# A change to a kernel

A Trainium2 kernel in raw Bass. Each change is traced through the code before it is run; then its result is given, and at the end why.

## The inputs

From the reference program:

~~~python
kernel_name = 'mk_decoder_postln_d2_seqx_r4_0fb831'
~~~

The reference program's inputs, by name, type and shape:

~~~text
x: float32 [8, 256, 256]
ctx_1024: float32 [8, 256, 256]
L0_attn_Wq: float32 [256, 256]
L0_attn_Wk: float32 [256, 256]
L0_attn_Wv: float32 [256, 256]
L0_attn_Wo: float32 [256, 256]
L0_attn_bo: float32 [256]
L0_attn_ln_g: float32 [256]
L0_attn_ln_b: float32 [256]
L0_attn_q_gamma: float32 [64]
L0_attn_k_gamma: float32 [64]
L0_xattn_wq_w: float32 [256, 1024]
L0_xattn_wq_b: float32 [1024]
L0_xattn_wk_w: float32 [256, 1024]
L0_xattn_wk_b: float32 [1024]
L0_xattn_wv_w: float32 [256, 1024]
L0_xattn_wv_b: float32 [1024]
L0_xattn_mk: float32 [1, 128, 1024]
L0_xattn_mv: float32 [1, 128, 1024]
L0_xattn_wo_w: float32 [1024, 256]
L0_xattn_wo_b: float32 [256]
L0_ffn_gamma: float32 [256]
L0_ffn_beta: float32 [256]
L0_ffn_Wr: float32 [256, 8]
L0_ffn_br: float32 [8]
L0_ffn_W1: float32 [8, 256, 1024]
L0_ffn_b1: float32 [8, 1024]
L0_ffn_W2: float32 [8, 1024, 256]
L0_ffn_b2: float32 [8, 256]
L1_attn_A_log: float32 [256, 16]
L1_attn_D: float32 [256]
L1_attn_dt_proj_w: float32 [256, 64]
L1_attn_dt_proj_b: float32 [256]
L1_attn_x_proj_w: float32 [64, 256]
L1_attn_B_proj_w: float32 [16, 256]
L1_attn_C_proj_w: float32 [16, 256]
L1_xattn_Wq: float32 [256, 256]
L1_xattn_bq: float32 [256]
L1_xattn_Wk: float32 [256, 256]
L1_xattn_bk: float32 [256]
L1_xattn_Wv: float32 [256, 256]
L1_xattn_bv: float32 [256]
L1_xattn_Wo: float32 [256, 256]
L1_xattn_bo: float32 [256]
L1_ffn_Wg: float32 [256, 8]
L1_ffn_Wu: float32 [8, 256, 512]
L1_ffn_Wd: float32 [8, 512, 256]
L1_ffn_W1: float32 [256, 512]
L1_ffn_W2: float32 [512, 256]
~~~

## The kernel

This version passes the check below. Parts that the changes do not touch are left out, as marked.

~~~python
import math
import concourse.bass as bass
from concourse import mybir
from contextlib import ExitStack
ALU = mybir.AluOpType
ACT = mybir.ActivationFunctionType
AX = mybir.AxisListType
TOP_K = 2
SLOTS = 256
LN_EPS = 1e-5
RMS_EPS = 1e-8
SCALE = 64 ** -0.5
DT_MIN, DT_MAX = 0.001, 0.1
def attention_layers(nc, sems, x_in, ctx_in, x, empty, logits, w):
    fp32, fp32r = mybir.dt.float32, mybir.dt.float32r
    B, S, D = x_in.shape
    HX, MEM = 16, w["mvx"].shape[0]
    P0, PX = 2, HX // 2
    ND, KD = S // 128, D // 128
# ... lines 20 to 23 left out
    NS = B * U0
    UNITS = NS + B * UX
    SELF_PAIRS = B * P0
# ... lines 27 to 30 left out
    with ctx:
# ... lines 32 to 49 left out
        wox = parts_of(region1, 0, (PX, D))
# ... lines 51 to 67 left out
        first_gb = after_wox(0, 2, D).rearrange("p (n d) -> p n d", n=2)
        first_rows = after_wox(2 * D, ND, D).rearrange("p (t d) -> p t d", t=ND)
# ... lines 70 to 93 left out
        st = {n: sb(f"st_{n}", [128, ND, 6]) for n in ("x", "x1", "xo", "first")}
        mv = {n: sb(f"mv_{n}", [128, ND, 2]) for n in ("x", "x1", "xo", "first")}
        root = {n: sb(f"root_{n}", [128, ND]) for n in ("x", "x1", "xo", "first")}
# ... lines 97 to 116 left out
        def put(v, kind, b, part=0, parts=1):
            if 0 <= b < B:
                JOBS_AT.setdefault(v, []).append((kind, b, part, parts))
        for t in range(-3, B + 3):
# ... lines 121 to 128 left out
        for i in range(-1, B + 1):
# ... lines 130 to 136 left out
            put(v + 27, "rT", i - 1)
# ... lines 138 to 143 left out
        NUMBER, BANK, BEFORE, HIGH, DONE_AT = {}, {}, {}, {}, {}
# ... lines 145 to 148 left out
        for v in range(FIRST, END):
            m = pair_at(v, V_LAG)
            for kind, b, part, parts in JOBS_AT.get(v, []) + ([("pv", m, 0, 1)] if m is not None else []):
# ... lines 152 to 163 left out
                if part == parts - 1 and kind != "pv":
                    NUMBER[kind, b] = len(NUMBER)
# ... lines 166 to 169 left out
        MOVE = {job: n for n, job in enumerate(MOVES)}
        LAST_IN_PT_BANK = max(b for kind, b in BANK if kind == "pv" and BANK[kind, b] == LAST_PT_BANK)
        CHUNKS = [("wo0", 0, 2)] + [("wk", c, 5 + 3 * c) for c in range(4)] + [("mk", c, 16 + 2 * c) for c in range(2)] \
            + [("wv", c, 20 + 3 * c) for c in range(4)] + [("wq", c, 34 + 3 * c) for c in range(4)] + [("wox", c, NS + 18 + 2 * c) for c in range(4)]
        CHUNK_AT = {v: (n, name, c) for n, (name, c, v) in enumerate(CHUNKS)}
        SPLIT_DONE = {name: n + 1 for n, (name, c, v) in enumerate(CHUNKS)}
        staged = {"wqkv": pT[:].rearrange("p a b c s -> p (a b c s)")[:, 0:KD * 3 * D].rearrange("p (k n) -> p k n", k=KD),
                  "wo0": stage[:, 0:KD * D].rearrange("p (k n) -> p k n", k=KD), "mk": stage[:].rearrange("p (k n) -> p k n", k=PX),
                  "wk": vx[:, 0:KD, :], "wv": vx[:, 0:KD, :], "wq": vx[:, 0:KD, :],
                  "wox": scratch[:, ND * 2 * D:ND * 2 * D + PX * D].rearrange("p (k n) -> p k n", k=PX)}
        split = {"wo0": wo0, "wk": [t[:] for t in wk], "wv": [t[:] for t in wv], "wq": [t[:] for t in wq],
                 "mk": [k_stack[:, :, part, 0:MEM] for part in range(2)], "wox": wox}
        def chunk_of(name, c, a):
            if name == "wo0":
                return a
            if name in ("mk", "wox"):
# ... lines 186 to 189 left out
        first_loaded = sem("first_loaded"); first_gained = sem("first_gained"); first_ready = sem("first_ready"); first_stored = sem("first_stored"); rT_copied = sem("rT_copied"); rL_added = sem("rL_added")
        x_loaded = [sem(f"x_loaded{b}") for b in range(B)]; ctx_loaded = sem("ctx_loaded")
        w_loaded = {n: sem(f"w_loaded_{n}") for n in staged}
        qkv_high = sem("qkv_high"); qkv_low = sem("qkv_low"); w_scaled = sem("w_scaled"); w_high = sem("w_high"); w_low = sem("w_low")
        ln_stats = {n: sem(f"ln_stats_{n}") for n in st}; ln_var = {n: sem(f"ln_var_{n}") for n in st}
        ln_eps = {n: sem(f"ln_eps_{n}") for n in st}; ln_root = {n: sem(f"ln_root_{n}") for n in st}; ln_done = {n: sem(f"ln_done_{n}") for n in st}
        bo0_added = sem("bo0_added"); box_added = sem("box_added"); x1_sum = sem("x1_sum"); xo_sum = sem("xo_sum")
        job_raw = sem("job_raw"); high = sem("high")
# ... lines 198 to 203 left out
        def wait_drained(eng, job):
# ... lines 205 to 223 left out
            elif kind == "rT":
# ... lines 225 to 245 left out
        with nc.Block() as block:
            @block.sync
            def _(sp):
# ... lines 249 to 259 left out
                for b in range(3, B):
# ... lines 261 to 267 left out
                for n, free_after in (("mk", "wo0"), ("wv", "wk"), ("wq", "wv")):
                    if n == "wq":
                        sp.wait_ge(w_low, SPLIT_DONE["mk"])
# ... lines 271 to 273 left out
                    sp.wait_ge(w_low, SPLIT_DONE[free_after])
# ... lines 275 to 281 left out
                        for part in range(2):
                            if kind[0] == "k":
                                sp.dma_start(as_bytes(k_stack[half(part), p, h, 0:S]), src[half(h), part, :]).then_inc(done, 16)
                            else:
                                sp.dma_start(as_bytes(q_stack[(PX * b + p) % Q_SLOTS][half(part), h, :, :]), src[half(h), :, :]).then_inc(done, 16)
                for v in range(FIRST, END):
                    for kind, b in DONE_AT.get(v, []):
                        if (kind, b) == ("q4", 0):
                            sp.wait_ge(o_raw, SELF_PAIRS)
                            sp.dma_start(staged["wox"], w["wox"]).then_inc(w_loaded["wox"], 16)
                        if (kind, b) == ("k5", 1):
                            sp.wait_ge(w_low, SPLIT_DONE["wox"])
                            for dst, src in ((first_gb[:, 0, :], w["g0"].partition_broadcast(128)), (first_gb[:, 1, :], w["b0"].partition_broadcast(128)),
# ... lines 295 to 301 stand in the diff
                            move(kind, b)
                        elif kind == "ctxT" and b + 1 < B:
                            sp.wait_ge(job_raw, NUMBER[kind, b] + 1)
                            sp.dma_start(cx[:], token_rows(ctx_in, b + 1)).then_inc(ctx_loaded, 16)
                sp.wait_ge(s_zero, 1)
                for table in empty:
                    sp.dma_start(table[0:1, :], zero[:]).then_inc(s_filled, 16)
                sp.wait_ge(s_filled, 16 * len(empty))
                sp.wait_ge(first_stored, 16 * B)
            @block.gpsimd
            def _(pool):
                nc.gpsimd.memset(ident[:], 0.0).then_inc(s_gc, 1)
                nc.gpsimd.memset(minus_half[:], -0.5).then_inc(s_gc, 1)
                pool.wait_ge(s_gc, 2)
                nc.gpsimd.affine_select(out=ident[:], in_=ident[:], compare_op=ALU.not_equal, fill=1.0, base=0,
                                        pattern=[[-1, 128]], channel_multiplier=1).then_inc(s_gc, 1)
                nc.gpsimd.memset(zero[:], 0.0).then_inc(s_zero, 1)
                def norm(u):
                    pool.wait_ge(recip, u // 2 + 1)
                    n, r = keys_of(u), u % RING
                    nc.gpsimd.tensor_tensor(pexp[:, r, 0:n], pexp[:, r, 0:n], rsum[:, r:r + 1].to_broadcast([128, n]), ALU.mult).then_inc(normed, 1)
                def take_root(name, b):
                    pool.wait_ge(ln_var[name], b + 1)
                    nc.gpsimd.tensor_scalar(root[name][:], mv[name][:, :, 1], LN_EPS, None, ALU.add).then_inc(ln_eps[name], 1)
                    pool.wait_ge(ln_eps[name], b + 1)
                    nc.gpsimd.tensor_tensor(root[name][:], root[name][:], minus_half[:], ALU.pow).then_inc(ln_root[name], 1)
# ... lines 328 to 340 stand in the diff
                    t, r = v // U0, v % U0
                    if 0 <= v - N_LAG < UNITS:
                        norm(v - N_LAG)
                    if r == 1 and 0 <= t + 2 < B:
                        low_rows(t + 2)
                    if r == 4 and 0 <= t + 3 < B:
                        take_root("x", t + 3)
                    if r == 5 and 0 <= t - 2 < B:
                        take_root("x1", t - 2)
                    if r == 7 and 0 <= t + 3 < B:
                        pool.wait_ge(s_bo0, 16)
                        pool.wait_ge(ln_done["x"], t + 4)
                        add_bias(t + 3, bo0, bo0_added)
                    i, r = (v - NS) // UX, (v - NS) % UX
                    if r == 21 and 0 <= i + 1 < B:
                        pool.wait_ge(s_bias, 80)
                        pool.wait_ge(job_raw, NUMBER["x1T", i + 1] + 1)
                        add_bias(i + 1, box, box_added)
                    if r == 13 and 0 <= i - 1 < B:
# ... lines 360 to 367 stand in the diff
                        nc.gpsimd.tensor_tensor(chunk_of(name, c, split[name][1]), chunk_of(name, c, staged[name]),
                                                chunk_of(name, c, split[name][0]), ALU.subtract).then_inc(w_low, 1)
            @block.scalar
            def _(act):
                nc.scalar.preload_act_table_set("natural_log_exp_and_others")
                def job(kind, b):
                    act.wait_ge(job_raw, NUMBER[kind, b] + 1)
                    return ps[BANK[kind, b]]
                def drain(kind, b):
                    bank = job(kind, b)
                    if (kind, b) == ("qkT0", 0):
                        act.wait_ge(s_scaled, 1)
                    if kind == "xnT":
# ... lines 381 to 384 left out
                        for dst in (xnf, xT[0]):
                            for k in range(KD):
                                last = nc.scalar.activation(dst[:, k, :], bank[:, k * S:(k + 1) * S], ACT.Identity, bias=gb[:, 1, k:k + 1], scale=gb[:, 0, k:k + 1])
# ... lines 388 to 403 left out
                    elif kind == "rT":
                        if b >= 1:
                            act.wait_ge(job_raw, NUMBER["rL", b - 1] + 1)
                        nc.scalar.copy(first_T, by_kd(bank[:])).then_inc(rT_copied, 1)
                    else:
                        n, p, bias = MOVE[kind, b], int(kind[1]), bkx if kind[0] == "k" else bqx
                        if n >= MOVE_SLOTS:
                            wait_moved(act, n - MOVE_SLOTS)
                        nc.scalar.activation(move_slots[n % MOVE_SLOTS][:, 0, :].bitcast(fp32r), bank[:, 0:S], ACT.Identity, bias=bias[:, p:p + 1]).then_inc(high, 1)
                def exponentials(u):
# ... lines 414 to 417 left out
                    nc.scalar.activation(pexp[:, r, 0:n], ps_s[score_bank(u)][:, 0:n], ACT.Exp, bias=nmax[:, r:r + 1],
# ... lines 419 to 431 left out
                for v in range(FIRST, END):
# ... lines 433 to 436 left out
                    if r == 2 and 0 <= t + 1 < B:
# ... lines 438 to 457 left out
            def _(dve):
                def job(kind, b):
                    dve.wait_ge(job_raw, NUMBER[kind, b] + 1)
                    return ps[BANK[kind, b]]
                def first_reader(kind, b):
# ... lines 463 to 466 left out
                    elif kind == "rL":
                        nc.vector.tensor_tensor(logits[:, ND * b:ND * b + ND, :], bank[:, 0:ND * E].rearrange("p (t e) -> p t e", t=ND),
                                                first_br.unsqueeze(1).to_broadcast([128, ND, E]), ALU.add).then_inc(rL_added, 1)
# ... lines 470 to 476 left out
                def low_part(kind, b):
                    dve.wait_ge(high, HIGH[kind, b] + 1)
                    bank = ps[BANK[kind, b]]
                    if kind in ("qkT0", "qkT1"):
                        of = tok(int(kind[3]))
                        for n, dst in enumerate((qself, kself)):
                            last = nc.vector.scalar_tensor_tensor(dst[1][:, b % 2, :, of], bank[:, 256 * n:256 * n + 256].rearrange("p (m s) -> p m s", m=P0),
                                                                  qkg[:, n:n + 1], dst[0][:, b % 2, :, of], ALU.mult, ALU.subtract)
                        last.then_inc(qk_low, 1)
                    elif kind == "ctxT":
                        nc.vector.tensor_tensor(cT[1][:], by_kd(bank[:]), cT[0][:], ALU.subtract).then_inc(c_low, 1)
                    elif kind == "x1T":
                        nc.vector.tensor_tensor(xT[1][:], by_kd(bank[:]), xT[0][:], ALU.subtract).then_inc(x1_low, 1)
                    else:
                        slot, p = move_slots[MOVE[kind, b] % MOVE_SLOTS], int(kind[1])
                        bias, done = (bkx, k_low) if kind[0] == "k" else (bqx, q_low)
                        nc.vector.scalar_tensor_tensor(slot[:, 1, :].bitcast(fp32r), bank[:, 0:S], bias[:, p:p + 1], slot[:, 0, :], ALU.add, ALU.subtract).then_inc(done, 1)
                def norm_stats(name, b):
                    for s in range(ND):
                        last = nc.vector.bn_stats(st[name][:, s, :], x[:, ND * b + s, :])
                    last.then_inc(ln_stats[name], 1)
                def norm_aggr(name, b):
                    dve.wait_ge(ln_stats[name], b + 1)
                    for s in range(ND):
                        last = nc.vector.bn_aggr(mv[name][:, s, :], st[name][:, s, :])
                    last.then_inc(ln_var[name], 1)
                def normalise(name, b, dst):
                    dve.wait_ge(ln_root[name], b + 1)
# ... lines 505 to 510 stand in the diff
                def refine_root(b):
                    dve.wait_ge(rms_guess, b + 1)
                    nc.vector.tensor_tensor(rms_step[:], rms[:], rms_root[:], ALU.mult).then_inc(rms_moved, 1)
                    dve.wait_ge(rms_moved, b + 1)
                    nc.vector.scalar_tensor_tensor(rms_step[:], rms_step[:], -0.5, rms_root[:], ALU.mult, ALU.mult).then_inc(rms_stepped, 1)
                    dve.wait_ge(rms_stepped, b + 1)
                    nc.vector.scalar_tensor_tensor(rms_root[:], rms_step[:], 1.5, rms_root[:], ALU.add, ALU.mult).then_inc(rms_done, 1)
                def norm_qk(b, s):
                    dve.wait_ge(rms_done, b + 1)
                    bank = ps[BANK[f"qk{s}", b]]
                    nc.vector.tensor_tensor(sq[:, s, :].rearrange("p (h d) -> p h d", d=64), bank[:].rearrange("p (h d) -> p h d", d=64),
                                            rms_root[:, s * 8:s * 8 + 8].unsqueeze(2).to_broadcast([128, 8, 64]), ALU.mult).then_inc(qk_normed, 1)
                for v in range(FIRST, END):
# ... lines 524 to 533 left out
                    if m is not None:
                        dve.wait_ge(o_high, m + 1)
                        parts = [t_[:, m % P0, :] for t_ in oTs] if m < SELF_PAIRS else [t_[:, m % PX, :] for t_ in oT]
                        nc.vector.tensor_tensor(parts[1], ps[BANK["pv", m]][:, 0:S], parts[0], ALU.subtract).then_inc(o_split, 1)
                    if r in (0, 1) and 0 <= t + 1 < B:
# ... lines 539 to 542 left out
                    if r == 3 and 0 <= t + 1 < B:
                        refine_root(t + 1)
                    if r in (3, 4) and 0 <= t + 1 < B:
# ... lines 546 to 554 left out
                    if 0 <= t + 3 < B:
# ... lines 556 to 561 left out
                        if r == 6:
                            if b >= 1:
                                dve.wait_ge(job_raw, NUMBER["xnT", b - 1] + 1)
                            normalise("x", b, xn)
                    if 0 <= t - 2 < B:
# ... lines 567 to 572 left out
                        if r == 7:
                            normalise("x1", b, rows(b))
                    i, r = (v - NS) // UX - 1, (v - NS) % UX
                    if 0 <= i < B:
                        if r == 12:
                            dve.wait_ge(xo_sum, i + 1)
                            norm_stats("xo", i)
                        if r == 13:
                            norm_aggr("xo", i)
                        if r == 16:
                            normalise("xo", i, rows(i))
                        if r == 19:
                            dve.wait_ge(ln_done["xo"], i + 1)
# ... lines 586 to 598 stand in the diff
                    if v == -7:
                        dve.wait_ge(s_qkg, 32)
                        nc.vector.tensor_scalar(qkg[:, 0:1], qkg[:, 0:1], SCALE, None, ALU.mult).then_inc(s_scaled, 1)
                    if v == FIRST + 7:
                        dve.wait_ge(qkv_high, 1)
                        nc.vector.tensor_tensor(wqkv[1], staged["wqkv"], wqkv[0], ALU.subtract).then_inc(qkv_low, 1)
                dve.wait_ge(rL_added, B)
            @block.tensor
            def _(pe):
                both = lambda t, f: [f(t[0]), f(t[1])]
                def product(out, terms, start=True, stop=True):
                    n = 0
# ... lines 611 to 676 left out
                def run_job(kind, b, part, parts):
# ... lines 678 to 680 left out
                    if kind == "xnT":
                        pe.wait_ge(ln_done["x"], b + 1)
# ... lines 683 to 693 left out
                        pe.wait_ge(qk_normed, 2 * b + s + 1)
                        for k in range(4):
                            last = nc.tensor.transpose(bank[:, k * 128:k * 128 + 128], sq[:, s, k * 128:k * 128 + 128], ident[:])
                    elif kind == "oself":
                        pe.wait_ge(w_low, SPLIT_DONE["wo0"])
                        pe.wait_ge(o_split, P0 * b + P0)
                        for s in range(ND):
                            last = product(bank[:, s * D:s * D + D], [(both(oTs, lambda t: t[:, p, tok(s)]), both(wo0, lambda t: t[:, p, :])) for p in range(P0)])
                    elif kind == "ctxT":
                        pe.wait_ge(ctx_loaded, 16 * b + 16)
                        last = transposed(bank, cx)
                    elif kind == "x1T":
# ... lines 706 to 712 stand in the diff
                        for s in range(ND):
                            for k in range(KD):
                                last = nc.tensor.matmul(bank[:, s * E:s * E + E], first_T[:, k, tok(s)], first_wr[:, k, :], start=(k == 0), stop=(k == KD - 1))
                    elif kind == "ox":
                        pe.wait_ge(o_split, SELF_PAIRS + PX * b + part + 1)
                        pe.wait_ge(w_low, SPLIT_DONE["wox"])
                        for s in range(ND):
                            last = product(bank[:, s * D:s * D + D], [(both(oT, lambda t: t[:, part, tok(s)]), both(wox, lambda t: t[:, part, :]))],
                                           start=(part == 0 and s == 0), stop=(part == PX - 1 and s == ND - 1))
                    elif kind[0] == "k":
                        p = int(kind[1])
                        pe.wait_ge(w_low, SPLIT_DONE["wq"])
# ... lines 725 to 735 left out
                    if part == parts - 1:
                        last.then_inc(job_raw, 1)
# ... lines 738 to 751 left out
def moe_layer(nc, block, sems, name, x, x_out, ready, arrivals, carried, early_loads, prob, w_router, w_up, b_up, w_down, b_down, table, results, act, shared, renorm):
    fp32, fp32r, i32, u32 = mybir.dt.float32, mybir.dt.float32r, mybir.dt.int32, mybir.dt.uint32
    D = x.shape[2]
# ... lines 755 to 757 left out
    KD, FT, TT = D // 128, F // 128, T // 128
# ... lines 759 to 770 left out
    assert X_STEP > FT - 1 - AHEAD and (shared or 3 < FT - AHEAD)
    GROUP = 4
    GROUPS = TT // GROUP
    ENDS = (0, 2, 5, TT // 2, TT // 2 + 3, TT - 2, TT)
    PARTS = [slice(a, b) for a, b in zip(ENDS, ENDS[1:])]
    LAST = len(PARTS) - 1
    SUMMED_ON_PE = {n: range(part.start, part.stop - 1) for n, part in enumerate(PARTS)}
    BANK_OF_PART = {0: (7, 0), LAST: (7, 1), **{n: (n - 1, 0) for n in range(1, LAST)}}
    PAIRS = 2 * TT
    routed = lambda j: j >= TILES_SHARED
    parts_of = lambda j: 2 if not routed(j) or ORDER[j - TILES_SHARED] < DOUBLES else 1
    columns = lambda j: 128 * parts_of(j)
    half_at = lambda j: 2 * ORDER[j - TILES_SHARED] if parts_of(j) == 2 else DOUBLES + ORDER[j - TILES_SHARED]
# ... lines 784 to 790 stand in the diff
    def rows_at(j, ft):
        if shared and ft == 0 and j + 1 in (TILES_SHARED, TILES_SHARED + 1):
            return j + 1
        if ft == X_STEP and j + 2 < TILES and not (shared and j + 2 in (TILES_SHARED, TILES_SHARED + 1)):
            return j + 2
        if not shared and (j, ft) == (0, 3):
            return 1
        return None
    RING = 4
    FIRST_SINGLE = (TILES - SINGLES) * FT
    assert parts_of(TILES - SINGLES) == 1 and parts_of(TILES - SINGLES - 1) == 2
    W_BUFS = 3 if shared else 2
    X_BUFS = 3 if shared else 2
    W_SETS = 3 if shared else 2
    LOOK = W_SETS - 1
    Y_BUFS, B_BUFS = 4, 4
# ... lines 807 to 811 left out
    with ctx:
# ... lines 813 to 827 left out
        mv = sb("mv", [128, TT, 2])
# ... lines 829 to 869 left out
        if arrivals is None:
            w1 = [carried["up"]] + [sb(f"w1_{b}", [128, KD, F])[:] for b in range(1, W_BUFS)]
            w2 = [carried["down"]] + [sb(f"w2_{b}", [128, FT, D])[:] for b in range(1, W_BUFS)]
        else:
            arrived_rows, arrived_parts, arrived_sems = arrivals
            weight_bufs = arrived_rows[:].rearrange("p t n d -> p (t n d)")
            w1 = [weight_bufs[:, b * KD * F:(b + 1) * KD * F].rearrange("p (k f) -> p k f", k=KD) for b in range(W_BUFS)]
            w2 = [weight_bufs[:, (W_BUFS + b) * KD * F:(W_BUFS + b + 1) * KD * F].rearrange("p (f d) -> p f d", f=FT) for b in range(W_BUFS)]
# ... lines 878 to 914 left out
        def arrived(n):
            return w1[n % W_BUFS], w2[n % W_BUFS]
        def loads_to(n):
            return 16 * (n // W_BUFS + (n % W_BUFS > 0 or not shared))
# ... lines 919 to 923 left out
        def low_ready(eng, n, c):
            eng.wait_ge(w_low_dve if on_dve(n, c) else w_low_pool, lows_to(n, c, on_dve(n, c)))
# ... lines 926 to 930 left out
        def make_low(op, n, c, done):
            wb = n % W_SETS
            op(chunk(c, (w1s[wb][1], w2s[wb][1])), chunk(c, arrived(n)),
               chunk(c, (w1s[wb][0], w2s[wb][0])), ALU.subtract).then_inc(done, 1)
# ... lines 935 to 945 left out
        up_loaded = [sem(f"up_loaded{b}") for b in range(W_BUFS)]; down_loaded = [sem(f"down_loaded{b}") for b in range(W_BUFS)]
        xT_raw = sem("xT_raw"); xT_split = sem("xT_split"); xT_high = sem("xT_high"); y_shared = sem("y_shared")
        w_high = sem("w_high"); w_low_pool = sem("w_low_pool"); w_low_dve = sem("w_low_dve"); bias_ready = sem("bias_ready"); min_ready = sem("min_ready")
# ... lines 949 to 965 left out
        def _(sp):
            rows_ready(sp)
            if b_down is not None:
                sp.dma_start(b1_all[:], b_up[0:E].rearrange("e p f -> p e f")).then_inc(s_ctb, 16)
                sp.dma_start(b2s[:], b_down).then_inc(s_ctb, 16)
                for e in range(CT_RING):
                    sp.dma_start(ct_w[e], w_down[e]).then_inc(s_ctw[e], 16)
            def load_constant(e):
                sp.wait_ge(s_ctm, e - CT_RING + 1)
                sp.dma_start(ct_w[e % CT_RING], w_down[e]).then_inc(s_ctw[e % CT_RING], 16)
            def load_weights(j):
                n, half, wb = weights_of(j)
                at = TILES_SHARED + ORDER[j - TILES_SHARED]
                e = sp.value_load(te[0:1, at:at + 1], min_val=0, max_val=w_up.shape[0] - 1)
# ... lines 980 to 986 stand in the diff
                        hidden_ready(sp, (n - B_BUFS + 1) * FT - 1)
                    sp.dma_start(b1[:, n % B_BUFS, :], b_up[bass.ds(e, 1)].rearrange("a p f -> p (a f)")).then_inc(b1_loaded[n % B_BUFS], 16)
                up_part, down_part = arrived(n)
                sp.dma_start(up_part, w_up[bass.ds(e, 1)].rearrange("a p k f -> p (a k) f")).then_inc(up_loaded[n % W_BUFS], 16)
                if single(n - W_BUFS):
                    sp.wait_ge(h_used, (j - W_BUFS + 2) * FT + 1)
                sp.dma_start(down_part, w_down[bass.ds(e, 1)].rearrange("a p f d -> p (a f) d")).then_inc(down_loaded[n % W_BUFS], 16)
            by_token = table[1:T + 1, :].rearrange("(p t) d -> p t d", t=TT)
            for g in range(GROUPS if shared else 0):
                t = slice(g * GROUP, (g + 1) * GROUP)
                sp.dma_start(by_token[:, t, :], x[:, t, :]).then_inc(s_stored[g], 16)
            if b_down is not None:
# ... lines 999 to 1029 left out
        def _(pool):
# ... lines 1031 to 1056 left out
            def low_part(j, c):
                n, half, wb = weights_of(j)
                if split_weights(n) and not on_dve(n, c):
                    pool.wait_ge(w_high, n * FT + c + 1)
                    make_low(nc.gpsimd.tensor_tensor, n, c, w_low_pool)
# ... lines 1062 to 1066 left out
            def slot_weights():
# ... lines 1068 to 1070 left out
                link(nc.gpsimd.tensor_tensor(wt_low[:], by_choice, wt_high[:], ALU.subtract))
                pool.wait_ge(s_numbers, 1)
                for part, values in enumerate((wt_high, wt_low)):
                    value = values[:].rearrange("p k t -> p (k t)").unsqueeze(2).to_broadcast([128, PAIRS, COLS])
                    link(nc.gpsimd.tensor_tensor(digits[:, :, part, :], high_hot, value, ALU.mult))
                pool.sem_inc(s_by_weight, 1)
# ... lines 1077 to 1082 left out
            def destinations():
# ... lines 1084 to 1086 left out
                link(nc.gpsimd.tensor_tensor(pad[:], dump[:], pad[:], ALU.subtract))
                link(nc.gpsimd.tensor_tensor(pad[:], pad[:], row_f[:], ALU.subtract))
# ... lines 1089 to 1121 left out
            if arrivals is None:
                link(nc.gpsimd.memset(minus_half[:], -0.5))
                for n, part in enumerate(PARTS[:LAST]):
                    pool.wait_ge(s_mv, n + 1)
                    link(nc.gpsimd.tensor_scalar(rstd[:, part], mv[:, part, 1], LN_EPS, None, ALU.add))
                    link(nc.gpsimd.tensor_tensor(rstd[:, part], rstd[:, part], minus_half[:, 0:part.stop - part.start], ALU.pow))
                    link(nc.gpsimd.tensor_scalar(shift[:, part], mv[:, part, 0], -1.0, None, ALU.mult))
                    nc.gpsimd.tensor_tensor(shift[:, part], shift[:, part], rstd[:, part], ALU.mult).then_inc(s_shift, 1)
        @block.scalar
        def _(act_e):
# ... lines 1132 to 1135 left out
            def high_part(weights, tile, c):
# ... lines 1137 to 1139 left out
                if c == 0:
                    act_e.wait_ge(up_loaded[n % W_BUFS], loads_to(n))
                    if tile is not None:
                        act_e.wait_ge(h_used, (tile + 2 - W_SETS) * FT + 1)
                if c == 1:
                    act_e.wait_ge(down_loaded[n % W_BUFS], loads_to(n))
# ... lines 1146 to 1159 left out
            def hidden(j, ft):
# ... lines 1161 to 1171 left out
                nc.scalar.activation(hid, hid, act,
                                     bias=b1[:, number % B_BUFS, ft:ft + 1] if b_up is not None else 0.0).then_inc(h_act, 1)
                if high_on_act(j, ft):
# ... lines 1175 to 1177 left out
                    if b_up is not None:
                        act_e.wait_ge(bias_ready, j + 1)
                        nc.scalar.activation(hs[0][:, ft % RING, 0:columns(j)], hid, ACT.Identity, bias=nb1[:, wb, ft:ft + 1]).then_inc(h_high_act, 1)
# ... lines 1181 to 1199 left out
            act_e.sem_inc(y_copied, 2)
# ... lines 1201 to 1203 left out
            else:
                act_e.sem_inc(w_high, FT)
# ... lines 1206 to 1223 left out
            if arrivals is None:
                nc.scalar.activation(red[:, 0:1], ones[:, 0:1], ACT.Sqrt)
                for n, part in enumerate(PARTS[:LAST]):
# ... lines 1227 to 1229 left out
                    for t in range(part.start, part.stop):
                        last = nc.scalar.activation(x[:, t, :], summed(t), ACT.Identity, bias=shift[:, t:t + 1], scale=rstd[:, t:t + 1])
# ... lines 1232 to 1234 left out
        def _(dve):
# ... lines 1236 to 1241 left out
            def norm_stats(cols):
# ... lines 1243 to 1246 left out
                for t in group:
                    last = nc.vector.bn_aggr(mv[:, t, :], stats[:, t, :])
                link(last)
                nc.vector.tensor_scalar(rstd[:, cols], mv[:, cols, 1], LN_EPS, None, ALU.add).then_inc(s_var, 1)
# ... lines 1251 to 1258 left out
            def softmax_scores():
# ... lines 1260 to 1265 left out
                nc.vector.tensor_tensor(prob[:], prob[:], red[:].unsqueeze(2).to_broadcast([128, TT, E]), ALU.subtract).then_inc(s_soft, 1)
            def probabilities():
# ... lines 1268 to 1274 left out
                link(nc.vector.tensor_tensor(prob[:], prob[:], red[:].unsqueeze(2).to_broadcast([128, TT, E]), ALU.mult))
# ... lines 1276 to 1283 left out
            def choices():
                nc.vector.tensor_copy(topf[:], topi[:, :, 0:2])
                link(nc.vector.tensor_tensor(wsum[:], top[:, :, 0], top[:, :, 1], ALU.add))
                if renorm:
                    link(nc.vector.reciprocal(red[:], wsum[:]))
                    nc.vector.tensor_tensor(wt[:], top[:, :, 0:2], red[:].unsqueeze(2).to_broadcast([128, TT, 2]), ALU.mult).then_inc(s_wt, 1)
                else:
                    nc.vector.tensor_copy(wt[:], top[:, :, 0:2]).then_inc(s_wt, 1)
            def one_hot():
                for k in range(2):
                    last = nc.vector.tensor_tensor(hot[:, k, :, :], iota_e[:].unsqueeze(1).to_broadcast([128, TT, E]),
                                                   topf[:, :, k:k + 1].to_broadcast([128, TT, E]), ALU.is_equal)
                link(last)
                nc.vector.tensor_tensor(hots[:], hot[:, 0, :, :], hot[:, 1, :, :], ALU.add).then_inc(s_hot, 1)
            def counts():
# ... lines 1299 to 1302 left out
                link(nc.vector.tensor_tensor(tot[:], incl[:], tot[:], ALU.subtract))
            pairs_end, singles_end, paired, to_pair, to_single = [cnt[:, 2 + n, :] for n in range(5)]
            def tile_bounds():
# ... lines 1306 to 1313 left out
                link(nc.vector.scalar_tensor_tensor(to_pair, pairs_end, 256.0, paired, ALU.mult, ALU.subtract))
                link(nc.vector.scalar_tensor_tensor(to_single, pairs_end, -256.0, to_single, ALU.mult, ALU.add))
            def tile_experts():
                for n, (end, place) in enumerate(((pairs_end, pairs_to), (singles_end, singles_to))):
                    last = nc.vector.tensor_tensor(cmp[:, n], end.unsqueeze(1).to_broadcast([128, TILES_ROUTED, E]),
                                                   place[:, 0:TILES_ROUTED].unsqueeze(2).to_broadcast([128, TILES_ROUTED, E]), ALU.is_le)
# ... lines 1320 to 1327 left out
            def ranks():
                by_token = lambda a: a.unsqueeze(1).to_broadcast([128, TT, E])
# ... lines 1330 to 1348 left out
            def high_digits():
                link(nc.vector.tensor_tensor(high_hot, iota_hi[:].unsqueeze(1).to_broadcast([128, PAIRS, COLS]),
                                             slot_hi[:].unsqueeze(2).to_broadcast([128, PAIRS, COLS]), ALU.is_equal))
            def numbers_by_high_digit():
                value = number[:].rearrange("p k t -> p (k t)").unsqueeze(2).to_broadcast([128, PAIRS, COLS])
                nc.vector.tensor_tensor(by_number, high_hot, value, ALU.mult).then_inc(s_by_number, 1)
            def low_digits(c):
                n = slice(c * PAIRS // 4, (c + 1) * PAIRS // 4)
                nc.vector.tensor_tensor(low_hot[:, n, :], iota_lo[:].unsqueeze(1).to_broadcast([128, PAIRS // 4, 128]),
                                        slot_lo[:, n].unsqueeze(2).to_broadcast([128, PAIRS // 4, 128]), ALU.is_equal).then_inc(s_low_hot, 1)
# ... lines 1359 to 1412 left out
            def split_x(j):
# ... lines 1414 to 1416 left out
                nc.vector.tensor_tensor(xT[:, b, 1], view, xT[:, b, 0], ALU.subtract).then_inc(xT_split, 1)
# ... lines 1418 to 1423 left out
            def split_hidden(j, ft):
# ... lines 1425 to 1447 left out
                    dve.wait_ge(h_act, n + 1)
                    dve.wait_ge(h_used, n + 2 + FT - RING)
                    if b_up is not None:
                        nc.vector.tensor_scalar(hs[0][:, r, of], hid, nb1[:, wb, ft:ft + 1], None, ALU.add).then_inc(h_high, 1)
                    else:
                        nc.vector.tensor_copy(hs[0][:, r, of], hid).then_inc(h_high, 1)
                    dve.wait_ge(h_high, n + 1 - on_act)
                if b_up is not None:
                    nc.vector.scalar_tensor_tensor(hs[1][:, r, of], hid, nb1[:, wb, ft:ft + 1], hs[0][:, r, of], ALU.add, ALU.subtract).then_inc(h_split, 1)
                else:
                    nc.vector.tensor_tensor(hs[1][:, r, of], hid, hs[0][:, r, of], ALU.subtract).then_inc(h_split, 1)
            dve.sem_inc(h_split, FT + 1)
# ... lines 1460 to 1466 stand in the diff
                probabilities()
                maxima()
                indices(0)
                indices(1)
                choices()
                one_hot()
                counts()
                tile_bounds()
                tile_experts()
                ranks()
                slot_numbers()
                slot_digits()
# ... lines 1479 to 1487 left out
            else:
                for c in range(FT):
                    dve.wait_ge(w_high, c + 1)
                    make_low(nc.vector.tensor_tensor, 0, c, w_low_dve if on_dve(0, c) else w_low_pool)
# ... lines 1492 to 1494 left out
            for j in range(TILES):
                for ft in range(FT):
# ... lines 1497 to 1509 left out
                    if new_weights(j + LOOK) and on_dve(weights_of(j + LOOK)[0], ft) and split_weights(weights_of(j + LOOK)[0]):
# ... lines 1511 to 1519 left out
            if arrivals is None:
                for n, part in enumerate(PARTS):
# ... lines 1522 to 1530 left out
                    for t in range(part.start, part.stop):
                        last = nc.vector.bn_aggr(mv[:, t, :], stats[:, t, :])
                    if n < LAST:
                        last.then_inc(s_mv, 1)
                    else:
                        link(last)
                        nc.vector.tensor_scalar(rstd[:, part], mv[:, part, 1], LN_EPS, None, ALU.add).then_inc(s_var, 1)
                inverse_root(PARTS[LAST])
                for t in range(PARTS[LAST].start, TT):
                    last = nc.vector.tensor_scalar(x[:, t, :], summed(t), mv[:, t, 0:1], rstd[:, t:t + 1], ALU.subtract, ALU.mult)
# ... lines 1541 to 1543 left out
        def _(pe):
            rows_ready(pe)
            pe.sem_inc(xT_raw, 2)
            pe.sem_inc(h_used, FT + 1)
# ... lines 1548 to 1551 left out
            def constant(e):
                pe.wait_ge(s_ctp, 1)
                pe.wait_ge(s_ctw[e % CT_RING], (e // CT_RING + 1) * 16)
                for ft in range(FT):
                    c = slice(ft % 4 * 32, ft % 4 * 32 + 32)
                    last = nc.tensor.matmul(ps_ct[c, :], b1_all[:, e, ft:ft + 1].to_broadcast([128, 32]), ct_w[e % CT_RING][:, ft, :],
# ... lines 1558 to 1619 left out
            def up(j, ft):
# ... lines 1621 to 1625 left out
                if parts_of(j) == 1 and ft == 0:
                    pe.wait_ge(up_loaded[number % W_BUFS], loads_to(number))
# ... lines 1628 to 1639 left out
            def down(j, ft):
# ... lines 1641 to 1649 left out
                if parts_of(j) == 1:
                    if ft == 0:
                        pe.wait_ge(down_loaded[number % W_BUFS], loads_to(number))
# ... lines 1653 to 1704 left out
def state_space_and_linear_layers(nc, block, sems, used_sems, x, arrivals, carried, early, S, w, ctx_in, lw):
    fp32 = mybir.dt.float32
    TT, D = x.shape[1:]
# ... lines 1708 to 1711 left out
    CH, NB, TC = T // W, W // S, W // 128
# ... lines 1713 to 1724 left out
    with ctx:
# ... lines 1726 to 1742 left out
        mv = {z: sb(f"mv_{z}", [128, TC, 2]) for z in "yz"}
# ... lines 1744 to 1783 left out
        E, FT = carried["wr"].shape[2], carried["down"].shape[1]
# ... lines 1785 to 1790 left out
        SEQS, ND = T // S, S // 128
# ... lines 1792 to 1797 left out
        JOBS = [f"{j}.0" for j in AHEAD_JOBS.values()]
# ... lines 1799 to 1801 left out
        NUMBER = {j: i for i, j in enumerate(JOBS)}
        on_dve = lambda j: j[0] in "DZ"
        COUNT = {j: sum(on_dve(m) == on_dve(j) for m in JOBS[:i + 1]) for j, i in NUMBER.items()}
        bank_of = lambda name: j_banks[NUMBER[name] % 2][:]
# ... lines 1806 to 1820 left out
        def _(sp):
            def load_context(b):
                if b >= 2:
                    sp.wait_ge(j_raw, NUMBER[f"LcT.{b - 2}"] + 1)
# ... lines 1825 to 1849 left out
        def _(pool):
# ... lines 1851 to 1879 left out
            def last_root(i):
                z, cols = "yz"[i // 2], slice(i % 2 * 2, i % 2 * 2 + 2)
                pool.wait_ge(f_var, i + 1)
                nc.gpsimd.tensor_scalar(rstd[z][:, cols], mv[z][:, cols, 1], LN_EPS, None, ALU.add).then_inc(f_eps, 1)
# ... lines 1884 to 1892 left out
            def inverse_root(c, z):
# ... lines 1894 to 1896 left out
                nc.gpsimd.tensor_scalar(rstd[z][:], mv[z][:, :, 1], LN_EPS, None, ALU.add).then_inc(s_eps[z], 1)
                nc.gpsimd.tensor_scalar(shift[z][:], mv[z][:, :, 0], -1.0, None, ALU.mult).then_inc(s_mean[z], 1)
# ... lines 1899 to 1903 left out
            def add_bias(c, half):
                b = c * 2 + half
                pool.wait_ge(j_raw, NUMBER[f"X{half}.{c}"] + 1)
                pool.wait_ge(j_act, COUNT[f"Lb.{b}"])
                nc.gpsimd.tensor_tensor(x[:, b * ND:(b + 1) * ND, :], x[:, b * ND:(b + 1) * ND, :],
                                        lbias[:, b, :].unsqueeze(1).to_broadcast([128, ND, D]), ALU.add).then_inc(biased_rows, 1)
# ... lines 1910 to 1912 left out
            def low_part(n):
                pool.wait_ge(carried["high"], n + 1)
                of = lambda up, down: chunk_of(n, up, down)
                nc.gpsimd.tensor_tensor(of(carried["up_parts"][1], carried["down_parts"][1]), of(carried["up"], carried["down"]),
                                        of(carried["up_parts"][0], carried["down_parts"][0]), ALU.subtract).then_inc(carried["low"], 1)
            for n in range(ON_POOL):
                arrived_root(n)
            for u in range(UNITS):
# ... lines 1921 to 1927 left out
                nc.gpsimd.tensor_tensor(halves(hc[:, u % HC_RING, :]), halves(h[:, u % H_RING, :]),
                                        bc_rows[:, u % BC_RING, 1, :].unsqueeze(1).to_broadcast([128, KD, W]), ALU.mult).then_inc(weighted, 1)
# ... lines 1930 to 1964 left out
        def _(act):
            nc.scalar.preload_act_table_set("natural_log_exp_and_others")
            experts_done(act)
            def taken(name):
                act.wait_ge(j_raw, NUMBER[name] + 1)
# ... lines 1970 to 1980 left out
            def softplus(c):
# ... lines 1982 to 1984 left out
                nc.scalar.activation(delta[:, :, cols(c)], delta[:, :, cols(c)], ACT.Ln, bias=one[:, 0:1]).then_inc(dt_soft, 1)
            def first_softplus(k):
# ... lines 1987 to 1989 left out
                nc.scalar.activation(delta[:, k, cols(0)], delta[:, k, cols(0)], ACT.Ln, bias=one[:, 0:1]).then_inc(dt_soft, 1)
# ... lines 1991 to 2004 left out
            def normalise(c, z):
                act.wait_ge(s_shift[z], c + 1)
                for t in range(TC):
                    last = nc.scalar.activation(x[:, c * TC + t, :], x[:, c * TC + t, :], ACT.Identity, bias=shift[z][:, t:t + 1], scale=rstd[z][:, t:t + 1])
                last.then_inc(s_norm[z], 1)
            def normalise_arrived(n):
                act.wait_ge(m_shift, n - ON_POOL + 1)
                for t in range(arrived_parts[n].start, arrived_parts[n].stop):
                    last = nc.scalar.activation(x[:, t, :], x[:, t, :], ACT.Identity, bias=shift_m[:, t:t + 1], scale=rstd_m[:, t:t + 1])
# ... lines 2014 to 2029 left out
            def linear(job, b):
# ... lines 2031 to 2034 left out
                elif job == "Lk":
                    for m in range(KD):
                        last = nc.scalar.activation(kT[:, m, :], halves_of[:, m, :], ACT.Identity, bias=lbk[:, m:m + 1])
# ... lines 2038 to 2042 left out
                elif job == "Lc":
                    for m in range(KD):
                        last = nc.scalar.activation(cmT[:, m, :], p[:, m * 128:m * 128 + 128], ACT.Identity, bias=lbv[:, m:m + 1])
# ... lines 2046 to 2068 left out
            def exponentials(b):
                act.wait_ge(k_maxed, b + 1)
                for m in range(KD):
                    last = nc.scalar.activation(kT[:, m, :], kT[:, m, :], ACT.Exp, bias=k_nmax[:, m:m + 1], accum_out=k_sums[:, m:m + 1])
# ... lines 2073 to 2091 left out
            for u in range(UNITS):
# ... lines 2093 to 2108 left out
                if c >= 1:
# ... lines 2110 to 2113 left out
                    for z in "yz":
                        if n == NORM_AT[z]:
                            normalise(c - 1, z)
# ... lines 2117 to 2135 left out
        def _(dve):
            def biased(c, k):
                name = f"D{k}.{c}"
                dve.wait_ge(j_raw, NUMBER[name] + 1)
# ... lines 2140 to 2148 left out
            def inputs(u):
# ... lines 2150 to 2155 left out
                nc.vector.tensor_tensor(halves(inp[:, u % I_RING, :]), dx[:, :, cols(c)], b_ps[:].unsqueeze(1).to_broadcast([128, KD, W]), ALU.mult).then_inc(inp_ready, 1)
            def row_statistics(c, z):
# ... lines 2158 to 2164 left out
                for t in range(TC):
                    last = nc.vector.bn_aggr(mv[z][:, t, :], stats[z][:, t, :])
                last.then_inc(s_var[z], 1)
            def attended(c, half):
                name, b = f"Z{half}.{c}", 2 * c + half
                rows = x[:, b * ND:(b + 1) * ND, :]
                dve.wait_ge(j_raw, NUMBER[name] + 1)
# ... lines 2172 to 2192 left out
            def normalise_arrived(n):
                dve.wait_ge(m_root, n + 1)
                for t in range(arrived_parts[n].start, arrived_parts[n].stop):
                    last = nc.vector.tensor_scalar(x[:, t, :], x[:, t, :], mv_m[:, t, 0:1], rstd_m[:, t:t + 1], ALU.subtract, ALU.mult)
                last.then_inc(m_norm, 1)
            def last_statistics(i):
# ... lines 2199 to 2209 left out
                for t in (2 * half, 2 * half + 1):
                    last = nc.vector.bn_aggr(mv[z][:, t, :], stats[z][:, t, :])
                last.then_inc(f_var, 1)
            def last_normalise(i):
                z, half = "yz"[i // 2], i % 2
                dve.wait_ge(f_root, i + 1)
                for t in (2 * half, 2 * half + 1):
                    last = nc.vector.tensor_scalar(x[:, LAST * TC + t, :], x[:, LAST * TC + t, :], mv[z][:, t, 0:1], rstd[z][:, t:t + 1], ALU.subtract, ALU.mult)
# ... lines 2218 to 2286 left out
        def _(pe):
            def start(name):
                j = NUMBER[name]
                if j >= 2:
                    before = JOBS[j - 2]
                    if on_dve(before):
# ... lines 2293 to 2376 left out
            def linear(job, b):
# ... lines 2378 to 2414 left out
                else:
                    nc.tensor.matmul(bank[:, 0:D], ident[:], lbo[:], start=True, stop=False)
                    for k in range(KD):
                        last = nc.tensor.matmul(bank[:, 0:D], lbq[:, k:k + 1].to_broadcast([128, 128]), cwo[:, k, :], start=False, stop=(k == KD - 1))
# ... lines 2419 to 2435 left out
            nc.tensor.matmul(b_ps[:], ident[:, 0:1].to_broadcast([128, 128]), rbc[:, cols(0)], start=True, stop=True).then_inc(b_copied, 1)
# ... lines 2437 to 2477 left out
    FT, D = w_down.shape[2], w_down.shape[3]
# ... lines 2479 to 2486 left out
def decoder(nc, a, out):
    fp32 = mybir.dt.float32
    B, S, D = a["x"].shape
    T = B * S
# ... lines 2491 to 2524 left out
def kernel(**inputs):
# ... lines 2526 to 2537 left out
    arrays = {
# ... lines 2539 to 2542 left out
        "wq": tiles(g[X + "wq_w"]), "wk": tiles(g[X + "wk_w"]), "wv": tiles(g[X + "wv_w"]), "wox": tiles(g[X + "wo_w"]),
        "bqx": column(g[X + "wq_b"]), "bkx": column(g[X + "wk_b"]), "bvx": g[X + "wv_b"], "box": g[X + "wo_b"],
        "mk": tiles(g[X + "mk"][0].T), "mvx": g[X + "mv"][0],
# ... lines 2546 to 2562 left out
~~~

## The check

Each version is built for the chip and then run in the instruction-level simulator with its race detector on. The run must end, and the outputs must be finite and agree with the reference within bounds. A version can fail by a data race, a semaphore race, a deadlock, NaN or inf, wrong values, a read of memory that it has not written, or a refusal by the build. The simulator fills memory that was never written with NaN and refuses most reads of bytes that still belong to an earlier tile.

## Change 1, to the kernel above

~~~diff
--- before.py
+++ after.py
@@ -295,7 +295,7 @@
                                              (first_br, w["br0"].partition_broadcast(128)), (first_wr, w["wr0"].rearrange("(k p) e -> p k e", p=128))):
                                 sp.dma_start(dst, src).then_inc(first_loaded, 16)
                         if kind == "rT":
-                            sp.wait_ge(first_ready, b + 1)
+                            sp.wait_ge(first_ready, ND * b + ND)
                             by_token = empty[0][1:B * S + 1, :].rearrange("(p t) d -> p t d", t=B * ND)
                             sp.dma_start(by_token[:, ND * b:ND * b + ND, :], first_rows).then_inc(first_stored, 16)
                         if (kind, b) in MOVE:
@@ -328,13 +328,6 @@
                 def low_rows(b):
                     pool.wait_ge(high, HIGH["xnT", b] + 1)
                     nc.gpsimd.tensor_tensor(xT[1][:], xnf[:], xT[0][:], ALU.subtract).then_inc(xT_low, 1)
-                def first_layer_rows(b):
-                    pool.wait_ge(first_loaded, 64)
-                    pool.wait_ge(ln_done["first"], b + 1)
-                    gain, bias = [first_gb[:, n, :].unsqueeze(1).to_broadcast([128, ND, D]) for n in range(2)]
-                    nc.gpsimd.tensor_tensor(first_rows, first_rows, gain, ALU.mult).then_inc(first_gained, 1)
-                    pool.wait_ge(first_gained, b + 1)
-                    nc.gpsimd.tensor_tensor(first_rows, first_rows, bias, ALU.add).then_inc(first_ready, 1)
                 def add_bias(b, bias, done):
                     nc.gpsimd.tensor_tensor(rows(b), rows(b), bias[:].unsqueeze(1).to_broadcast([128, ND, D]), ALU.add).then_inc(done, 1)
                 for v in range(FIRST, END):
@@ -360,8 +353,6 @@
                         take_root("xo", i - 1)
                     if r == 20 and 0 <= i - 1 < B:
                         take_root("first", i - 1)
-                    if r == 24 and 0 <= i - 1 < B:
-                        first_layer_rows(i - 1)
                     if v - 1 in CHUNK_AT:
                         n, name, c = CHUNK_AT[v - 1]
                         pool.wait_ge(w_high, n + 1)
@@ -505,6 +496,20 @@
                     for s in range(ND):
                         last = nc.vector.tensor_scalar(dst[:, s, :], x[:, ND * b + s, :], mv[name][:, s, 0:1], root[name][:, s:s + 1], ALU.subtract, ALU.mult)
                     last.then_inc(ln_done[name], 1)
+                def gained_row(b, s):
+                    if s == 0:
+                        dve.wait_ge(ln_var["first"], b + 1)
+                        if b >= 1:
+                            dve.wait_ge(first_stored, 16 * b)
+                            dve.wait_ge(job_raw, NUMBER["rT", b - 1] + 1)
+                        else:
+                            dve.wait_ge(w_low, SPLIT_DONE["wox"])
+                            dve.wait_ge(first_loaded, 64)
+                    nc.vector.scalar_tensor_tensor(first_rows[:, s, :], x[:, ND * b + s, :], mv["first"][:, s, 0:1], first_gb[:, 0, :], ALU.subtract, ALU.mult).then_inc(first_gained, 1)
+                def whole_row(b, s):
+                    dve.wait_ge(ln_root["first"], b + 1)
+                    dve.wait_ge(first_gained, ND * b + s + 1)
+                    nc.vector.scalar_tensor_tensor(first_rows[:, s, :], first_rows[:, s, :], root["first"][:, s:s + 1], first_gb[:, 1, :], ALU.mult, ALU.add).then_inc(first_ready, 1)
                 def sum_squares(b, s):
                     dve.wait_ge(squared, 2 * b + s + 1)
                     nc.vector.tensor_reduce(rms[:, s * 8:s * 8 + 8], sq[:, s, :].rearrange("p (h d) -> p h d", d=64), AX.X, ALU.add).then_inc(sq_sum, 1)
@@ -586,13 +591,10 @@
                             norm_stats("first", i)
                         if r == 20:
                             norm_aggr("first", i)
-                        if r == 23:
-                            if i >= 1:
-                                dve.wait_ge(first_stored, 16 * i)
-                                dve.wait_ge(job_raw, NUMBER["rT", i - 1] + 1)
-                            else:
-                                dve.wait_ge(w_low, SPLIT_DONE["wox"])
-                            normalise("first", i, first_rows)
+                        if r in (22, 23):
+                            gained_row(i, r - 22)
+                        if r in (24, 25):
+                            whole_row(i, r - 24)
                     if v == NS - 16:
                         dve.wait_ge(s_bias, 80)
                         nc.vector.tensor_scalar(bqx[:], bqx[:], SCALE, None, ALU.mult).then_inc(s_scaled, 1)
@@ -706,7 +708,7 @@
                         pe.wait_ge(ln_done["x1"], b + 1)
                         last = transposed(bank, rows(b))
                     elif kind == "rT":
-                        pe.wait_ge(first_ready, b + 1)
+                        pe.wait_ge(first_ready, ND * b + ND)
                         last = transposed(bank, first_rows)
                     elif kind == "rL":
                         pe.wait_ge(rT_copied, b + 1)
@@ -784,7 +786,7 @@
     transfers = lambda j, bufs: 16 * sum(parts_of(i) for i in range(TILES_SHARED, j + 1) if i % bufs == j % bufs)
     single = lambda n: n >= shared and parts_of(n - shared + TILES_SHARED) == 1
     split_weights = lambda n: not single(n)
-    on_dve = lambda n, c: c < 3 or n % 2 == 0 if FT == 4 else c % 2 == 0
+    on_dve = lambda n, c: shared or c % 2 == 0
     high_on_act = lambda j, ft: j < TILES_SHARED or (ft % 4 in (1, 3) if FT == 4 else ft in (1, 4, 6))
     highs_on_act = lambda j, ft: sum(high_on_act(i, f) for i in range(j + 1) for f in range(FT if i < j else ft + 1))
     lows_to = lambda n, c, dve: sum(on_dve(i, m) == dve and split_weights(i) for i in range(-2, n + 1) for m in range(FT if i < n else c + 1))
@@ -980,7 +982,8 @@
                 if single(n - W_BUFS):
                     sp.wait_ge(h_raw, (j - W_BUFS + 1) * FT)
                 else:
-                    sp.wait_ge(w_low_pool, lows_to(n - W_BUFS, FT - 1, False))
+                    if not shared:
+                        sp.wait_ge(w_low_pool, lows_to(n - W_BUFS, FT - 1, False))
                     sp.wait_ge(w_low_dve, lows_to(n - W_BUFS, FT - 1, True))
                 if b_up is not None:
                     if n >= B_BUFS:
@@ -1460,7 +1463,8 @@
             dve.sem_inc(xT_split, 2)
             if shared:
                 dve.wait_ge(carried["low"], FT)
-            dve.sem_inc(w_low_pool, lows_to(-1 + shared, FT - 1, False))
+            if not shared:
+                dve.sem_inc(w_low_pool, lows_to(-1 + shared, FT - 1, False))
             dve.sem_inc(w_low_dve, lows_to(-1 + shared, FT - 1, True))
             if not shared:
                 softmax_scores()
~~~

### Trace

1. The diff, hunk by hunk.
- SP "rT" store: threshold on `first_ready` goes from `b + 1` to `ND * b + ND`; touches `first_rows`, `first_stored`.
- Pool: `first_layer_rows` and its call at r == 24 are removed, with the waits on `first_loaded` 64, `ln_done["first"]` and `first_gained`.
- DVE: new `gained_row`, `whole_row`; they touch `first_rows`, `x`, `mv["first"]`, `root["first"]`, `first_gb`, `first_gained`, `first_ready`.
- DVE loop: `normalise("first", ...)` at r == 23 becomes four calls at r = 22..25.
- PE "rT": threshold `ND * b + ND`.
- MoE `on_dve`: `shared or c % 2 == 0`.
- SP `load_weights`: the `w_low_pool` wait is kept only when not shared.
- DVE start: the `w_low_pool` increment is kept only when not shared.

2. Value of ND. `bank[:, k * S:(k + 1) * S]` for KD chunks, `tok(s)`, `rsum` of `2 * b + s` and the `qkT` split in 256 columns all fit S = 256, D = 256, ND = 2. Then `r in (22, 23)` gives s = 0, 1 and covers every row of `first_rows`; whole rows at 24, 25 do too. For b = 0, `first_ready` reaches 1 then 2; b = 1: 3, 4; last: 2B. SP and PE wait 2, 4, ..., 2B. Only `whole_row` now increments it, so the counts match.

3. Arithmetic. `gained_row` computes (x - mean) * gain; `whole_row` computes that * root + bias. The old result was (x - mean) * root * gain + bias. Equal up to fp32 rounding. The mean and root operands are [128, 1] scalars of fp32 statistics, tensors are in SBUF over all partitions, so VectorE may take them and both inputs start in the same quadrant.

4. Reads of `gained_row`. `mv["first"]` comes from `bn_aggr` on the same engine; the Trainium skill's Vector engine page warns that a DVE successor can read a fresh statistic stale without a semaphore. Is it closed? `dve.wait_ge(ln_var["first"], b + 1)` stands at s == 0, and the increment is on the last aggregate; s = 1 comes later on the same queue. `x` rows were written by `normalise("xo", ...)`, and `dve.wait_ge(ln_done["xo"], i + 1)` at r == 19 precedes. `first_gb` is written by DMA: `dve.wait_ge(first_loaded, 64)` at b = 0 demands all four transfers of 16. Later trips follow that wait on DVE.

5. Writes of `gained_row`. For b = 0, `first_rows` lies on the bytes of the staged `wox` in `scratch`, and the former wait on `w_low` for "wox" is kept. For b = 1 the store of batch 0 must have ended (`first_stored` 16) and the transposes must have read (`job_raw` for rT of 0). Both are waited at s == 0 before either row. Row s = 1 is covered by the same two waits, as they concern the whole tile.

6. `whole_row` reads and writes row s in place. The RAW on the row: `first_gained` at 2b + s + 1; at r = 24 of batch 0 that is 1, at 25 it is 2, each incremented at 22, 23. `root["first"]`: `ln_root["first"]` at b + 1. Is `root["first"]` overwritten too soon by Pool for b + 1? Pool waits for `ln_var["first"]` b + 2, incremented by DVE at the next batch's r == 20. Between, DVE at r = 22 of the next batch is too late to help, but the whole rows of b are issued at 24, 25 of the previous period, and PE's rT of b waits on `first_ready`. VectorE is strict FIFO, and the skill says a next operation held by DRAIN starts after the pipe empties; the aggregate that raises `ln_var` therefore ends after those rows read. `mv["first"]` is rewritten only after `whole_row(b)` has waited for `ln_root`, so Pool's read of it is over.

7. Deadlock in the attention part? DVE now stands on `first_loaded` at v = NS + UX + 22, where Pool stood two steps later. SP issues those loads at the DONE_AT of ("k5", 1), after `w_low` of "wox", whose last chunk is at NS + 24, Pool's subtraction at NS + 25. The K pairs of batch 1 must exist before the units of batch 1 that use pair 5, which start at about NS + UX + 20 if UX is 32. The lines that place k5 are left out; a score pair cannot use it before its move, so it is needed ahead of r = 22. SP's moves ahead of it need DVE work of earlier steps only. `ln_root` at r = 24 needs Pool's r = 20 step, which asks for DVE work of r <= 20. PE's rT is put at +27, after DVE's 25. The order stays acyclic, and END already covers +27.

8. Waits lost with the block. PE's rL reads `first_wr` and DVE reads `first_br`: formerly ordered through Pool's `first_loaded` wait. Now PE waits `rT_copied`, which follows rT, which follows `first_ready`, which follows DVE's `first_loaded`; DVE reads `first_br` after its own wait. `ln_done["first"]` is no longer incremented; no printed line waits for it, and left-out lines are not guessed.

9. `on_dve` for the layer without shared experts. The printed assert `3 < FT - AHEAD` needs FT above 4 there, so the old expression was already `c % 2 == 0`. Nothing moves. Is the value a boolean for `on_dve(i, m) == dve`? With `shared` False the result is the comparison. With `shared` True or 1 it equals True. Larger counts are unlikely: DVE waits only FT carried lows for the preloaded weights.

10. The shared layer, FT 4. Every chunk counts for DVE. `lows_to(0, 3, True)` spans i = -2, -1, 0: 12, and DVE's `sem_inc` gives 12. For n = 1, `low_ready` on chunk 3 waits 16. Formerly chunk 3 of odd n went to Pool. DVE's loop condition `on_dve(..., ft)` now takes ft = 3 as it did for even n. Pool's `low_part` has `not on_dve(n, c)` and skips. The lines that start weights 1 are left out; the printed ones all ask `on_dve`.

11. `load_weights` in the shared layer: n = 3 overwrites buffer 0 and waits `w_low_dve` >= 12, given after `carried["low"]`. n = 4 waits `lows_to(1, 3, True)` = 16: all four lows of weights 1, each after its high part by `w_high`. No Pool read of the buffer remains in this layer, and the one ahead of it is covered by `carried["low"]`, so the dropped wait guarded nothing. `lows_to(..., False)` is 0, hence the removed increment of 0 loses nothing.

12. Does DVE at ft = 3 wait on ScalarE work that waits on DVE? For even n the same pair of instructions stood in the same place; the ring of three sets does not depend on parity. The added subtraction is SBUF to SBUF and its destination's old reader is covered through `w_high`, since `high_part` waits `h_used` at c == 0.

13. Weighing. No fault follows from the printed lines. The riskiest new access is `whole_row`'s in-place read of `first_rows` and `root["first"]`, closed by `dve.wait_ge(first_gained, ND * b + s + 1)` and `dve.wait_ge(ln_root["first"], b + 1)`. What remains is the unseen start of weights 1 and any unseen wait on `ln_done["first"]`, which would hang. The forecast is a pass.

Verdict before the run: it passes the check (chance of passing: 86 in 100).

### Result

The version passed the check.

## Why change 1 passed

A near version failed with a data race:

~~~text
RaceCondition: Single-core race (core 0)
READ(a_mv_first) without proper synchronization with prior op WRITE(a_mv_first) which is DVE instruction #1143, but this READ is only synchronized with DVE instructions through #1140.
Prior Instruction I-6247 : DVE BNStatsAggregate wait:S[a_ln_stats_first]>=7 out=[dt.float32@a_mv_first_set:[[4, 128], [1, 2]]] in=[dt.float32@a_st_first_set:[[12, 128], [1, 6]]] 
[cut]
~~~

From that version to this one:

~~~diff
--- before.py
+++ after.py
@@ -499,4 +499,5 @@
                 def gained_row(b, s):
                     if s == 0:
+                        dve.wait_ge(ln_var["first"], b + 1)
                         if b >= 1:
                             dve.wait_ge(first_stored, 16 * b)
~~~

The likeliest place to break was the read of `mv["first"]` in `gained_row`. In the kernel before the change the only printed DVE reader of that tile was `normalise("first", ...)`, which first waits `ln_root["first"]`. Pool raises that in `take_root` only after waiting `ln_var["first"]`, so the root wait covered the statistic too.

`gained_row` subtracts the mean without waiting for the root, so that cover is gone. The line that keeps it right is `dve.wait_ge(ln_var["first"], b + 1)` at s == 0. Its increment stands on the last `bn_aggr` of the batch, and row s = 1 follows on the same queue.

The near version differs by this line alone. Its message names a write of `a_mv_first` by a `BNStatsAggregate` waiting `>=7`, so b = 6, DVE #1143, while the reader was synchronized only through #1140. The reader is likely `gained_row(6, 0)`; the message does not name it. For b = 6 the remaining waits concern `first_stored` and the rT of batch 5, neither of which covers the aggregate.

The deciding rule comes from the message and from the skill's Vector engine page: program order on VectorE does not make a read after a write safe; a semaphore wait does. Whether that missing wait gives stale data on a chip with other DVE work in between is not run.

The row-by-row `first_gained` and `first_ready` counts, 2b + s + 1 and 2b + 2, also agree.

The trace in hindsight. The forecast was right. Step 4 decided it: it asked whether a DVE successor could read a fresh statistic stale and closed it with the very wait the near version lacks. No step that the forecast rests on proves false, but step 2 misnames one thing: the printed waits at `2 * b + s + 1` are on `squared` and `qk_normed`, while `rsum` is indexed by `u % RING`. Step 2 inferred ND = 2 from shapes; the message supports it, with an `a_mv_first` row of 4 elements for [ND, 2]. Step 7 guessed UX and the placing of k5, and step 9 needed AHEAD, all left out. Step 11's order of the lows after `w_high` in the tile loop also rests on left-out lines. The pass settles, for the simulator, the doubts about a hang from `ln_done["first"]` and about the start of weights 1.

To carry over. When a fused VectorE operation reads a statistic earlier than before, check whether the wait that used to cover it was indirect, through another engine's later result, and that a direct wait on the statistic's own semaphore replaces it.
